# A change to a kernel

A Trainium2 kernel in Tile. Each change is traced through the code before it is run; then its result is given, and at the end why.

## The inputs

From the reference program:

~~~python
kernel_name = 'mk_adj_resnorm_d2_adj_512_c753b2'
def setup_inputs(seed: int = 0):
    np.random.seed(seed)
    _w = jnp.asarray
    def _rec_inputs():
        import jax
        import jax.numpy as jnp
        _gk = jax.random.key(seed)
        x = 7.22e-05 + 1 * jax.random.normal(jax.random.fold_in(_gk, 1), (128, 128, 512), jnp.float32)
        _w = (1.0 + jnp.arange(128, dtype=jnp.float32)) ** -0.5
        _w = _w / _w.mean()
        _pij = jnp.clip(0.03125 * _w[:, None] * _w[None, :], 0.0, 1.0)
        _a = jax.random.uniform(jax.random.fold_in(_gk, 2), (128, 128, 128)) < _pij
        adj = _a.astype(jnp.int32)
        return x, adj
    x, adj = _rec_inputs()
    def _L0_gnn_setup():
        import jax, jax.numpy as jnp
        import numpy as np
        EMBED_DIM = 512
        N_HEADS = 8
        HEAD_DIM = EMBED_DIM // N_HEADS
        NEG_INF = -1000000000.0
        key = jax.random.key(seed)
        ks = jax.random.split(key, 10)
        bs, n_agents = (64, 256)
        inputs = jax.random.normal(ks[0], (bs, n_agents, EMBED_DIM), dtype=jnp.float32)
        adj = jax.random.randint(ks[1], (bs, n_agents, n_agents), 0, 2, dtype=jnp.int32)
        s = 1.0 / np.sqrt(EMBED_DIM)
        Wq = jax.random.normal(ks[2], (EMBED_DIM, EMBED_DIM), dtype=jnp.float32) * s
        Wk = jax.random.normal(ks[3], (EMBED_DIM, EMBED_DIM), dtype=jnp.float32) * s
        Wv = jax.random.normal(ks[4], (EMBED_DIM, EMBED_DIM), dtype=jnp.float32) * s
        Wo = jax.random.normal(ks[5], (EMBED_DIM, EMBED_DIM), dtype=jnp.float32) * s
        bq = jnp.zeros((EMBED_DIM,), jnp.float32)
        bk = jnp.zeros((EMBED_DIM,), jnp.float32)
        bv = jnp.zeros((EMBED_DIM,), jnp.float32)
        bo = jnp.zeros((EMBED_DIM,), jnp.float32)
        return {'inputs': inputs, 'adj': adj, 'Wq': Wq, 'bq': bq, 'Wk': Wk, 'bk': bk, 'Wv': Wv, 'bv': bv, 'Wo': Wo, 'bo': bo}
    _L0_gnn_all = _L0_gnn_setup()
    _L0_gnn_in = {k: v for k, v in _L0_gnn_all.items() if k in ('Wq', 'bq', 'Wk', 'bk', 'Wv', 'bv', 'Wo', 'bo', )}
    del _L0_gnn_all
    def _L1_gnn_setup():
        import jax, jax.numpy as jnp
        import numpy as np
        ALPHA = 0.2
        def _leaky(x):
            return jnp.where(x >= 0, x, ALPHA * x)
        key = jax.random.key(seed)
        k1, k2, k3, k4 = jax.random.split(key, 4)
        B, N, F_in, F_out = (4, 2048, 512, 512)
        h = jax.random.normal(k1, (B, N, F_in), dtype=jnp.float32)
        W = jax.random.normal(k2, (F_in, F_out), dtype=jnp.float32) * 0.05
        a = jax.random.normal(k3, (2 * F_out, 1), dtype=jnp.float32) * 0.05
        adj = jax.random.randint(k4, (B, N, N), 0, 2, dtype=jnp.int32)
        return {'h': h, 'W': W, 'a': a, 'adj': adj}
    _L1_gnn_all = _L1_gnn_setup()
    _L1_gnn_in = {k: v for k, v in _L1_gnn_all.items() if k in ('W', 'a', )}
    del _L1_gnn_all
    return {
        "x": x,
        "adj": adj,
        "L0_gnn_Wq": _L0_gnn_in["Wq"],
        "L0_gnn_bq": _L0_gnn_in["bq"],
        "L0_gnn_Wk": _L0_gnn_in["Wk"],
        "L0_gnn_bk": _L0_gnn_in["bk"],
        "L0_gnn_Wv": _L0_gnn_in["Wv"],
        "L0_gnn_bv": _L0_gnn_in["bv"],
        "L0_gnn_Wo": _L0_gnn_in["Wo"],
        "L0_gnn_bo": _L0_gnn_in["bo"],
        "L1_gnn_W": _L1_gnn_in["W"],
        "L1_gnn_a": _L1_gnn_in["a"],
    }
~~~

## The kernel

This version passes the check below.

~~~python
from contextlib import ExitStack
import concourse.bass as bass
import concourse.tile as tile
from concourse import mybir
from concourse.masks import make_identity
from concourse._compat import with_exitstack
F32 = mybir.dt.float32
BF16 = mybir.dt.bfloat16
I32 = mybir.dt.int32
AF = mybir.ActivationFunctionType
ALU = mybir.AluOpType
AX = mybir.AxisListType
PSUM = bass.MemoryType.PSUM
H = 8
GROUP = 4
EPS = 1e-5
ALPHA = 0.2
BIG = -1e30
@with_exitstack
def kernel_body(
    ctx: ExitStack,
    tc: tile.TileContext,
    x: bass.AP,
    adj: bass.AP,
    Wq: bass.AP,
    bq: bass.AP,
    Wk: bass.AP,
    bk: bass.AP,
    Wv: bass.AP,
    bv: bass.AP,
    Wo: bass.AP,
    bo: bass.AP,
    W1: bass.AP,
    a1: bass.AP,
    out: bass.AP,
):
    nc = tc.nc
    B, P, D = x.shape
    assert P == 128 and B % GROUP == 0 and D == 4 * P
    NC = D // P
    HD = D // H
    HALF = D // 2
    QSCALE = 1.0 / float(HD) ** 0.5
    const = ctx.enter_context(tc.tile_pool(name="const", bufs=1))
    big = ctx.enter_context(tc.tile_pool(name="big", bufs=2))
    work = ctx.enter_context(tc.tile_pool(name="work", bufs=1))
    small = ctx.enter_context(tc.tile_pool(name="small", bufs=3))
    dram = ctx.enter_context(tc.tile_pool(name="dram", bufs=3, space=bass.MemoryType.DRAM))
    ps_mm = ctx.enter_context(tc.tile_pool(name="ps_mm", bufs=5, space=PSUM))
    ps_st = ctx.enter_context(tc.tile_pool(name="ps_st", bufs=1, space=PSUM))
    def psum(name):
        return ps_mm.tile([P, D], F32, name=name, tag="mm")
    ident = const.tile([P, P], F32, name="ident")
    make_identity(nc, ident)
    mhalf = const.tile([P, 1], F32, name="mhalf")
    nc.gpsimd.memset(mhalf, -0.5)
    b_rows = small.tile([2 * NC, P], F32, name="b_rows", tag="e", bufs=1)
    b_cols = const.tile([P, 2, NC], F32, name="b_cols")
    def turn_biases():
        p_b = psum("p_b")
        nc.tensor.transpose(p_b[:, : 2 * NC], b_rows, ident[: 2 * NC, : 2 * NC])
        nc.vector.tensor_scalar_mul(b_cols[:, 0, :], p_b[:, :NC], QSCALE)
        nc.vector.tensor_copy(b_cols[:, 1, :], p_b[:, NC : 2 * NC])
    def load_blocks(w, columns, queue, spread_rows=True, only=None):
        for o, t in enumerate(columns):
            if only not in (None, o):
                continue
            if spread_rows:
                rows = w.rearrange("(q k c i) (o f) -> o q i k c f", q=4, k=2, c=2, o=2)
                for q in range(4):
                    queue.dma_start(t[32 * q : 32 * q + 32, :, :, :HALF], rows[o, q])
            else:
                rows = w.rearrange("(k c p) (o f) -> o k p c f", k=2, c=2, o=2)
                for k in range(2):
                    queue.dma_start(t[:, k, :, :HALF], rows[o, k])
    PLACE = (0, 1, 3, 6, 2, 5, 4)
    def right_blocks(t):
        return [
            lambda: nc.vector.tensor_sub(t[2], t[2], t[0]),
            lambda: nc.vector.tensor_sub(t[5], t[3], t[2]),
            lambda: nc.vector.tensor_sub(t[4], t[5], t[0]),
            lambda: nc.vector.tensor_sub(t[6], t[1], t[5]),
        ]
    def places(w):
        return [w[:, n] for n in range(7)]
    def columns(w):
        return w[:, 0:2], w[:, 2:4]
    wq = const.tile([P, 7, 2, HALF], F32, name="wq")
    wk = const.tile([P, 7, 2, HALF], F32, name="wk")
    wo = const.tile([P, 7, 2, HALF], F32, name="wo")
    w1 = const.tile([P, 7, 2, HALF + 1], F32, name="w1")
    wv = dram.tile([7, P, 2, HALF], F32, name="wv", bufs=1)
    bias_rows = const.tile([96, D], BF16, name="bias_rows")
    nc.gpsimd.memset(bias_rows, 0.0)
    ones = const.tile([96, P], BF16, name="ones")
    nc.gpsimd.memset(ones, 1.0)
    def load_wv():
        tiles = [big.tile([P, 2, 2, HALF], F32, name="wv_t", tag="v", bufs=3) for _ in range(3)]
        tiles.append(work.tile([P, 2, 2, HALF], F32, name="wv_t", tag="paT"))
        t = [tiles[n // 2][:, n % 2] for n in range(7)]
        load_blocks(Wv, tiles[:2], nc.sync)
        def write(n):
            return lambda: nc.sync.dma_start(wv[n], t[PLACE[n]])
        ops = right_blocks(t)
        return [write(0)] + ops + [write(n) for n in (4, 5, 1, 6, 3, 2)]
    def load_bias():
        bo_b = work.tile([P, D], F32, name="bo_b", tag="y")
        nc.sync.dma_start(bo_b, bo.partition_broadcast(P))
        ops = [lambda: nc.vector.tensor_sub(bo_b[:, HALF:], bo_b[:, HALF:], bo_b[:, :HALF])]
        def part(n):
            def split():
                row = slice(32 * n, 32 * n + 1)
                part = work.tile([P, D], BF16, name="b_part", tag="z")
                nc.vector.tensor_copy(part, bo_b)
                nc.vector.tensor_copy(bias_rows[row, :], part[row, :])
                nc.vector.tensor_sub(bo_b, bo_b, part)
            return split
        return ops + [part(n) for n in range(3)]
    def load_w1():
        load_blocks(W1, columns(w1), nc.sync)
        a_b = work.tile([P, 2, D], F32, name="a_b", tag="x1T")
        nc.sync.dma_start(
            a_b.rearrange("p s f -> p (s f)"),
            a1.rearrange("f o -> (f o)").partition_broadcast(P),
        )
        sums = small.tile([P, 2, 2, 2, 2], F32, name="wa", bufs=1)
        def dots(k, o, c):
            def run():
                for s in range(2):
                    scr = work.tile([P, HALF], F32, name="wa_scr", tag="x1S")
                    nc.vector.scalar_tensor_tensor(
                        scr,
                        w1[:, 2 * o + k, c, :HALF],
                        1.0,
                        a_b[:, s, o * HALF : (o + 1) * HALF],
                        op0=ALU.mult,
                        op1=ALU.mult,
                        accum_out=sums[:, s, k, o, c : c + 1],
                    )
            return run
        def last_column(k, o):
            def run():
                for c in range(2):
                    nc.vector.tensor_add(
                        w1[:, 2 * o + k, c, HALF:],
                        sums[:, o, k, 0, c : c + 1],
                        sums[:, o, k, 1, c : c + 1],
                    )
            return run
        every = [(k, o) for k in range(2) for o in range(2)]
        ops = [dots(k, o, c) for k, o in every for c in range(2)]
        return ops + [last_column(k, o) for k, o in every] + right_blocks(places(w1))
    X, XT, XS, Q, K, V, MF, PA, OT, X1T, X1, WH, ATT = ({} for _ in range(13))
    def spread(src):
        z = work.tile([P, 4, P], F32, name="xz", bufs=3)
        block = src.rearrange("(a i) (q e) -> q i a e", i=32, q=4)
        for q in range(4):
            nc.sync.dma_start(z[32 * q : 32 * q + 32], block[q])
        return z
    def transpose_blocks(dst, z):
        nc.vector.transpose(
            dst.rearrange("p c (a i) -> p a c i", i=32),
            z.rearrange("p a (c i) -> p a c i", i=32),
        )
    def load_x(b):
        X[b] = spread(x[b])
    def load_residual(b):
        X1[b] = work.tile([P, D], F32, name="x1", bufs=7)
        nc.sync.dma_start(X1[b], x[b])
    def transpose_x(b):
        g, j = divmod(b, GROUP)
        if j == 0:
            XT[g] = big.tile([P, NC, GROUP * P], F32, name="xT")
        transpose_blocks(XT[g][:, :, j * P : (j + 1) * P], X.pop(b))
    def sum_x(g):
        sums = big.tile([P, 3, 2, 2 * P], F32, name="xS")
        XS[g], add = left_blocks(XT[g], sums)
        return add
    def left_blocks(xT, sums):
        xt = xT.rearrange("p (i c) (h t) -> p i h c t", i=2, h=2)
        a11, a12, a21, a22 = (xt[:, i, h] for h in range(2) for i in range(2))
        def add():
            nc.gpsimd.tensor_add(sums[:, 0], a21, a22)
            nc.gpsimd.tensor_sub(sums[:, 1], sums[:, 0], a11)
            nc.gpsimd.tensor_sub(sums[:, 2], a11, a21)
            nc.gpsimd.tensor_sub(a21, a12, sums[:, 1])
        return (a11, a12, a21, a22, sums[:, 0], sums[:, 1], sums[:, 2]), add
    def strassen(bank, multiply, read, add):
        p, t = {}, {}
        def p1():
            p["y"] = bank("y")
            multiply(p["y"], 0, True)
            t[0] = read("t0", p["y"], 0)
        def p5():
            p["w"] = bank("w")
            multiply(p["w"], 4, True)
        def p6():
            multiply(p["y"], 5, False)
            t[2] = read("t2", p["y"], 1)
        def p2():
            p["x"] = bank("x")
            multiply(p["x"], 1, True)
            add(0, 0, p["x"], t[0])
        def p7():
            multiply(p["y"], 6, False)
            t[3] = read("t3", p["y"], 1)
            add(1, 1, p["w"], t[3])
        def p4():
            multiply(p["y"], 3, False)
            add(1, 0, p["y"], None)
        def p3():
            multiply(p["w"], 2, False)
            add(0, 1, p["w"], t[2])
        return [p1, p5, p6, p2, p7, p4, p3]
    def copy_out(dst, p, o, bias):
        if bias is None:
            nc.scalar.copy(dst, p)
            return
        for m in range(2):
            col = bias[:, 2 * o + m : 2 * o + m + 1]
            nc.scalar.activation(dst[:, m, :], p[:, m, :], AF.Identity, bias=col)
    def group_product(g, turn, weight, out, transposed_out, bias=None):
        def bank(role):
            tag = "abc"[("ywx".index(role) - turn) % 3]
            return ps_st.tile([P, 2, 2 * P], F32, name=f"st_{role}", tag=tag)
        def multiply(p, n, start):
            w, xs = weight(n), XS[g][n]
            for m in range(2):
                cols = slice(m * P, (m + 1) * P)
                for kc in range(2):
                    lhs, rhs = xs[:, kc, cols], w[:, kc, :]
                    if transposed_out:
                        lhs, rhs = w[:, kc, cols], xs[:, kc, :]
                    nc.tensor.matmul(
                        p[:, m, :],
                        lhs,
                        rhs,
                        start=start and m == 0 and kc == 0,
                        stop=True,
                        skip_group_check=True,
                    )
        def read(name, p, o):
            t = work.tile([P, 2, 2 * P], F32, name=f"st_{name}")
            copy_out(t, p, o, bias)
            return t
        def add(h, o, p, t):
            if t is None:
                copy_out(out(h, o), p, o, bias)
            else:
                nc.vector.tensor_add(out(h, o), p, t)
        return strassen(bank, multiply, read, add)
    def products(g):
        for h in range(2):
            Q[g, h] = big.tile([P, NC, HALF], F32, name="qT", bufs=4)
            K[g, h] = big.tile([P, NC, HALF], F32, name="kT", bufs=3)
            V[g, h] = big.tile([P, 2, D], F32, name="v", bufs=3)
        def features_first(dst):
            return lambda h, o: dst[g, h][:, 2 * o : 2 * o + 2, :]
        def tokens_first(dst):
            return lambda h, o: dst[g, h][:, :, o * HALF : (o + 1) * HALF]
        ring, todo = {}, [0, 4, 5, 1, 6, 3, 2]
        def fetch():
            if todo:
                n = todo.pop(0)
                ring[n] = work.tile([P, 2, HALF], F32, name="wv_n", bufs=3)
                nc.sync.dma_start(ring[n], wv[n])
        chains = [
            group_product(g, 3 * g, lambda n: wq[:, PLACE[n]], features_first(Q), True, b_cols[:, 0, :]),
            group_product(g, 3 * g + 1, lambda n: wk[:, PLACE[n]], features_first(K), True),
            group_product(g, 3 * g + 2, ring.pop, tokens_first(V), False),
        ]
        def with_fetch(step, n=1):
            def run():
                step()
                for _ in range(n):
                    fetch()
            return run
        chains[1][0] = with_fetch(chains[1][0], 2)
        chains[2][0] = with_fetch(chains[2][0])
        chains[1][5] = with_fetch(chains[1][5])
        for n in (1, 2, 3):
            chains[2][n] = with_fetch(chains[2][n])
        order = [chains[0][n] for n in ((0, 3, 1, 2, 4) if g == 0 else range(5))]
        if g == 0:
            first = order[0]
            order[0] = lambda: (first(), other_half())
        order += [chains[1][0], *chains[0][5:], *chains[1][1:5]]
        order += [chains[2][0], chains[1][6], chains[1][5], *chains[2][1:5]]
        return order + chains[2][5:]
    def pair_product(xs, w, add, bias=None):
        width = w.shape[-1]
        def multiply(p, n, start):
            if start and bias is not None and n in (0, 4):
                cols = slice(0, HALF) if n == 0 else slice(HALF, D)
                nc.tensor.matmul(
                    p[:, :width], ones, bias[:, cols], start=True, stop=True, skip_group_check=True
                )
                start = False
            for kc in range(2):
                nc.tensor.matmul(
                    p[:, :width],
                    xs[n][:, kc, :],
                    w[:, PLACE[n], kc, :],
                    start=start and kc == 0,
                    stop=True,
                    skip_group_check=True,
                )
        def read_out(name, p, o):
            t = work.tile([P, HALF + 1], F32, name=f"pr_{name}")
            nc.scalar.copy(t[:, :width], p[:, :width])
            return t[:, :width]
        return strassen(
            lambda role: psum(f"p_{role}"),
            multiply,
            read_out,
            lambda h, o, p, t: add(h, o, p[:, :width], t),
        )
    def load_mask(b):
        MF[b] = small.tile([P, P], I32, name="adj", bufs=2)
        nc.sync.dma_start(MF[b], adj[b])
    def mask_float(b):
        a = MF[b]
        MF[b] = small.tile([P, P], F32, name="mf", bufs=9)
        nc.scalar.copy(MF[b], a)
    def mask(b):
        nc.vector.tensor_scalar(MF[b], MF[b], 0.0, BIG, ALU.is_le, ALU.mult)
    class Softmax:
        def __init__(self, b):
            self.b = b
            q, k = (a[b // GROUP, b % GROUP // 2] for a in (Q, K))
            cols = slice(b % 2 * P, (b % 2 + 1) * P)
            self.lg = [psum(f"lg{r}").rearrange("p (c k) -> p c k", c=NC) for r in range(2)]
            for c in range(NC):
                for r in range(2):
                    rows = slice(r * HD, (r + 1) * HD)
                    nc.tensor.matmul(
                        self.lg[r][:, c, :], q[rows, c, cols], k[rows, c, cols], start=True, stop=True
                    )
        def maxima(self):
            self.pa = work.tile([P, 4, H, 32], F32, name="pa")
            by_head = self.pa.rearrange("p b h k -> p h b k")
            mf = MF[self.b].rearrange("p (b k) -> p b k", b=4)
            for r in range(2):
                nc.vector.tensor_add(
                    by_head[:, r * NC : (r + 1) * NC],
                    self.lg[r].rearrange("p c (b k) -> p c b k", b=4),
                    mf.unsqueeze(1).to_broadcast([P, NC, 4, 32]),
                )
            self.nmax = small.tile([P, H], F32, name="nmax")
            nc.vector.tensor_reduce(self.nmax, by_head, AX.XY, ALU.max, negate=True)
            self.sums = small.tile([P, H], F32, name="sums")
            self.rs = small.tile([P, H], F32, name="rs")
        def exp(self, *heads):
            for h in heads:
                nc.scalar.activation(
                    self.pa[:, :, h, :],
                    self.pa[:, :, h, :],
                    AF.Exp,
                    bias=self.nmax[:, h : h + 1],
                    accum_out=self.sums[:, h : h + 1],
                )
        def reciprocals(self, half):
            heads = slice(half * NC, (half + 1) * NC)
            nc.vector.reciprocal(self.rs[:, heads], self.sums[:, heads])
        def divide(self, *heads):
            for h in heads:
                nc.scalar.activation(
                    self.pa[:, :, h, :], self.pa[:, :, h, :], AF.Copy, scale=self.rs[:, h : h + 1]
                )
        def spread(self):
            d = dram.tile([P, 4, H * 32], F32, name="pa_dram")
            nc.sync.dma_start(d, self.pa.rearrange("p b h k -> p b (h k)"))
            self.paz = work.tile([P, 4, H * 32], F32, name="paz")
            block = d.rearrange("(a i) b e -> b i a e", i=32)
            for k in range(4):
                nc.sync.dma_start(self.paz[32 * k : 32 * k + 32], block[k])
        def transpose(self):
            self.paT = work.tile([P, H, P], F32, name="paT")
            nc.vector.transpose(
                self.paT.rearrange("p h (a i) -> p a h i", i=32),
                self.paz.rearrange("p a (h k) -> p a h k", k=32),
            )
    def attend(sm):
        b = sm.b
        v = V[b // GROUP, b % GROUP // 2][:, b % 2, :]
        p = psum("p_oT").rearrange("p (c q) -> p c q", c=NC)
        for c in range(NC):
            for r in range(2):
                h = 2 * c + r
                nc.tensor.matmul(
                    p[r * HD : (r + 1) * HD, c, :],
                    v[:, h * HD : (h + 1) * HD],
                    sm.paT[:, r * NC + c, :],
                    start=True,
                    stop=True,
                )
        pair, h = divmod(b, 2)
        def copy():
            if h == 0:
                OT[pair] = work.tile([P, NC, 2 * P], F32, name="oT")
            for c in range(NC):
                nc.scalar.activation(
                    OT[pair][:, c, h * P : (h + 1) * P],
                    p[:, c, :],
                    AF.Identity,
                    bias=b_cols[:, 1, c : c + 1],
                )
            if h == 1:
                sums = work.tile([P, 3, 2, P], F32, name="oS")
                OT[pair], add = left_blocks(OT[pair], sums)
                add()
        return copy
    def norm_stats(src):
        st = small.tile([P, 6], F32, name="st")
        nc.vector.bn_stats(st, src)
        mv = small.tile([P, 2], F32, name="mv")
        nc.vector.bn_aggr(mv, st)
        with tc.high_priority(offset=400):
            ve = small.tile([P, 1], F32, name="ve")
            nc.gpsimd.tensor_scalar_add(ve, mv[:, 1:2], EPS)
            rstd = small.tile([P, 1], F32, name="rstd")
            nc.gpsimd.tensor_tensor(rstd, ve, mhalf, ALU.pow)
        return mv[:, 0:1], rstd
    def normalize(dst, stats):
        nc.vector.tensor_scalar(dst, dst, stats[0], stats[1], ALU.subtract, ALU.mult)
    def project_o(pair):
        y = {}
        def residual(b, o, src):
            dst = X1[b][:, o * HALF : (o + 1) * HALF] if o is not None else X1[b]
            nc.vector.scalar_tensor_tensor(dst, src, 0.0, dst, op0=ALU.max, op1=ALU.add)
        stats, d = {}, {}
        def store(h):
            b = 2 * pair + h
            normalize(X1[b], stats[h])
            d[h] = dram.tile([P, D], F32, name="x1_dram")
            nc.sync.dma_start(d[h], X1[b])
        def spread_both():
            store(0)
            for h in (1, 0):
                X[2 * pair + h, 1] = spread(d[h])
        def add(h, o, p, t):
            b = 2 * pair + h
            if h == 0:
                if o == 0:
                    y[0] = work.tile([P, D], F32, name="y")
                nc.vector.tensor_add(y[0][:, o * HALF : (o + 1) * HALF], p, t)
                if o == 1:
                    residual(b, None, y[0])
                    stats[0] = norm_stats(X1[b])
                    store(1)
                    later.append(spread_both)
            elif o == 1:
                nc.vector.tensor_add(t, p, t)
                residual(b, 1, t)
            else:
                residual(b, 0, p)
                stats[1] = norm_stats(X1[b])
        return pair_product(OT.pop(pair), wo, add, bias_rows)
    def transpose_x1(b):
        pair, h = divmod(b, 2)
        if h == 0:
            X1T[pair] = work.tile([P, NC, 2 * P], F32, name="x1T")
        transpose_blocks(X1T[pair][:, :, h * P : (h + 1) * P], X.pop((b, 1)))
        if h == 1:
            sums = work.tile([P, 3, 2, P], F32, name="x1S")
            X1T[pair], add = left_blocks(X1T[pair], sums)
            add()
    def project_w(pair):
        for h in range(2):
            WH[2 * pair + h] = work.tile([P, 2, HALF + 1], F32, name="wh", bufs=4)
        def add(h, o, p, t):
            dst = WH[2 * pair + h][:, o, :]
            if t is None:
                nc.scalar.copy(dst, p)
            else:
                nc.vector.tensor_add(dst, p, t)
        return pair_product(X1T.pop(pair), w1, add)
    class EdgeSoftmax:
        def __init__(self, b):
            self.b = b
            s = WH[b][:, :, HALF : HALF + 1]
            self.p = psum("p_e").rearrange("p (c k) -> p c k", c=NC)
            nc.tensor.transpose(self.p[:, 0, :], s[:, 0, :].to_broadcast([P, P]), ident)
            nc.tensor.transpose(self.p[:, 1, :], MF.pop(b), ident)
            self.e = small.tile([P, P], F32, name="e", bufs=1)
            nc.scalar.activation(self.e, self.p[:, 0, :], AF.Identity, bias=s[:, 1, :])
        def maxima(self):
            e = self.e
            nc.vector.scalar_tensor_tensor(e, e, ALPHA, e, op0=ALU.mult, op1=ALU.max)
            self.att = small.tile([P, P], F32, name="att", bufs=2)
            nc.vector.tensor_add(self.att, self.p[:, 1, :], e)
            self.nmax = small.tile([P, 1], F32, name="nmax1")
            nc.vector.tensor_reduce(self.nmax, self.att, AX.X, ALU.max, negate=True)
        def exp(self):
            self.total = small.tile([P, 1], F32, name="total")
            nc.scalar.activation(self.att, self.att, AF.Exp, bias=self.nmax, accum_out=self.total)
        def divide(self):
            rt = small.tile([P, 1], F32, name="rt")
            nc.vector.reciprocal(rt, self.total)
            nc.vector.tensor_scalar(self.att, self.att, rt, None, ALU.mult)
    class Finish:
        def __init__(self, edge):
            self.b = edge.b
            p = psum("p_h")
            wh = WH.pop(self.b)[:, :, :HALF]
            nc.tensor.matmul(
                p.rearrange("p (o f) -> p o f", o=2), edge.att, wh, start=True, stop=True
            )
            self.z = work.tile([P, D], F32, name="z")
            nc.scalar.copy(self.z, p)
        def residual(self):
            z = self.z
            nc.vector.scalar_tensor_tensor(z, z, ALPHA, z, op0=ALU.mult, op1=ALU.max)
            nc.vector.tensor_add(z, z, X1.pop(self.b))
        def stats(self):
            self.st = norm_stats(self.z)
        def store(self):
            normalize(self.z, self.st)
            nc.sync.dma_start(out[self.b], self.z)
    def on(b):
        return 0 <= b < B
    engines = {
        mybir.EngineType.PE,
        mybir.EngineType.DVE,
        mybir.EngineType.Activation,
        mybir.EngineType.SP,
        mybir.EngineType.Pool,
    }
    ctx.enter_context(tc.manual_schedule(engines=engines))
    class Nothing:
        def __getattr__(self, name):
            return lambda *args: None
    none = Nothing()
    group_steps = []
    later = []
    chores = []
    sm = fin = edge = none
    def x_turns(t):
        if t < 0:
            return {-3: (), -2: (4,), -1: (5, 6, 7)}[t]
        return [b for b in [(), (t + 7, t + 8), (t + 8,), (t + 8,)][t % GROUP] if on(b)]
    x_rows = [work.tile([P, 2, D], F32, name="x_rows", tag=tag) for tag in ("pa", "paz")]
    for b in range(2):
        nc.sync.dma_start(x_rows[0][:, b, :], x[b])
    nc.sync.dma_start(b_rows[:NC, :], bq.rearrange("(c p) -> c p", p=P))
    nc.sync.dma_start(b_rows[NC:, :], bv.rearrange("(c p) -> c p", p=P))
    load_blocks(Wq, columns(wq), nc.scalar, only=0)
    for b in range(2):
        nc.scalar.dma_start(x_rows[1][:, b, :], x[2 + b])
    load_blocks(Wq, columns(wq), nc.sync, only=1)
    load_blocks(Wk, columns(wk), nc.sync)
    XT[0] = big.tile([P, NC, GROUP * P], F32, name="xT")
    def order_features(b):
        rows = x_rows[b // 2][:, b % 2, :]
        turned = work.tile([P, D], F32, name="x_turned", tag="xz", bufs=3)
        nc.vector.tensor_copy(
            turned.rearrange("p (c q i) -> p c q i", q=4, c=4),
            rows.rearrange("p (q c i) -> p c q i", q=4, c=4),
        )
        return turned
    def transpose_rows(b, turned, copy):
        p = psum("p_x").rearrange("p (c k) -> p c k", c=NC)
        for c in range(NC):
            nc.tensor.transpose(p[:, c, :], turned[:, c * P : (c + 1) * P], ident)
        copy(XT[0][:, :, b * P : (b + 1) * P], p)
    def scale(n):
        nc.vector.tensor_scalar_mul(wq[:, n], wq[:, n], QSCALE)
    wq_sums = right_blocks(places(wq))
    turned = [order_features(b) for b in range(2)]
    transpose_rows(0, turned[0], nc.vector.tensor_copy)
    transpose_rows(1, turned[1], nc.scalar.copy)
    turn_biases()
    scale(0)
    scale(1)
    add_x = sum_x(0)
    def other_half():
        for b in (2, 3):
            transpose_rows(b, order_features(b), nc.scalar.copy)
        scale(2)
        wq_sums[0]()
        add_x()
        scale(3)
        for op in wq_sums[1:]:
            op()
    chores += right_blocks(places(wk)) + load_wv()
    for t in range(-3, B + 9):
        pair_steps = []
        if t % GROUP == 1 and on(t + 3):
            group_steps = products((t + 3) // GROUP)
        if t % 2 == 1 and on(t - 3):
            pair_steps = project_o((t - 3) // 2)
        if t % 2 == 0 and on(t - 6):
            pair_steps = project_w((t - 6) // 2)
        def group(n=1):
            for _ in range(min(n, len(group_steps))):
                group_steps.pop(0)()
            for _ in range(min(3 * n if t == -3 else n, len(chores))):
                chores.pop(0)()
        def pair(n=1):
            for _ in range(min(n, len(pair_steps))):
                pair_steps.pop(0)()
        if on(t + 1):
            load_mask(t + 1)
        if t == -1:
            load_blocks(Wo, columns(wo), nc.sync, spread_rows=False)
            late_chores = right_blocks(places(wo)) + load_bias()
        if t == 1:
            late_chores = load_w1()
        if t in (0, 2):
            chores += late_chores
        last, sm = sm, Softmax(t) if on(t) else none
        while later:
            later.pop(0)()
        if t < 3:
            sm.maxima()
            group(2)
            if on(t - 2):
                load_residual(t - 2)
            if t == 0 and on(GROUP):
                sum_x(1)()
            sm.exp(0, 1, 2, 3)
            last.transpose()
            group()
            sm.reciprocals(0)
            sm.exp(4, 5, 6, 7)
            sm.reciprocals(1)
            sm.divide(0, 1, 2)
            group()
            copy_o = attend(last) if last is not none else none.copy
            sm.divide(3, 4)
            copy_o()
            sm.divide(5, 6, 7)
            if on(t + 1):
                mask_float(t + 1)
        else:
            sm.maxima()
            group()
            edge = EdgeSoftmax(t - 7) if on(t - 7) else none
            fin.residual()
            if on(t - 2):
                load_residual(t - 2)
            edge.maxima()
            fin.stats()
            if t % GROUP == 0 and on(t + GROUP):
                sum_x(t // GROUP + 1)()
            pair()
            sm.exp(0, 1, 2, 3)
            edge.exp()
            pair()
            sm.exp(4, 5)
            last.transpose()
            group()
            sm.reciprocals(0)
            pair()
            sm.exp(6)
            fin.store()
            sm.exp(7)
            edge.divide()
            pair()
            sm.reciprocals(1)
            sm.divide(0, 1, 2, 3)
            group()
            sm.divide(4, 5)
            pair()
            sm.divide(6, 7)
            if on(t + 1):
                mask_float(t + 1)
            copy_o = attend(last) if last is not none else none.copy
            if t % 2 == 0:
                copy_o()
            group()
        sm.spread()
        for b in x_turns(t):
            transpose_x(b)
        for b in x_turns(t + 1):
            load_x(b)
        if on(t + 1):
            mask(t + 1)
        pair(2)
        if t % 2 == 1 and t >= 3:
            copy_o()
        if t % 2 == 0:
            for b in (t - 4, t - 3):
                if on(b):
                    transpose_x1(b)
        group(21 if t % GROUP == 0 else 1)
        fin = Finish(edge) if edge is not none else none
_INS = [
    "x",
    "adj",
    "L0_gnn_Wq",
    "L0_gnn_bq",
    "L0_gnn_Wk",
    "L0_gnn_bk",
    "L0_gnn_Wv",
    "L0_gnn_bv",
    "L0_gnn_Wo",
    "L0_gnn_bo",
    "L1_gnn_W",
    "L1_gnn_a",
]
def kernel(**inputs):
    import numpy as _np
    import concourse.bacc as _bacc
    from concourse.bass_utils import run_bass_kernel_spmd as _run
    nc = _bacc.Bacc("TRN2", target_bir_lowering=False, num_devices=1)
    arrays, args = {}, []
    for name in _INS:
        a = _np.ascontiguousarray(inputs[name])
        arrays[f"in_{name}_dram"] = a
        args.append(
            nc.dram_tensor(
                f"in_{name}_dram", a.shape, mybir.dt.from_np(a.dtype), kind="ExternalInput"
            ).ap()
        )
    shape = tuple(inputs["x"].shape)
    args.append(nc.dram_tensor("out_0_dram", shape, F32, kind="ExternalOutput").ap())
    with tile.TileContext(nc) as tc:
        kernel_body(tc, *args)
    r = _run(nc, [arrays], core_ids=[0])
    return r.results[0]["out_0_dram"]
~~~

## The check

Each version is built for the chip and then run in the instruction-level simulator with its race detector on. The run must end, and the outputs must be finite and agree with the reference within bounds. A version can fail by a data race, a semaphore race, a deadlock, NaN or inf, wrong values, a read of memory that it has not written, or a refusal by the build. The simulator fills memory that was never written with NaN and refuses most reads of bytes that still belong to an earlier tile. Tile gives a tile its slot at its first write; tiles of one tag take their slots in the order in which the code first writes them, while other ready work may be reordered; a deadlock over slots is found when the kernel is built. The race detector takes semaphore waits and drains, with what follows from them, as order. Queue order serves between TensorE's matmuls and transposes, except in the row-tile case below; on another engine it does not order a compute instruction's write after an earlier compute instruction's read, whatever the distance. It also counts as data races, when nothing orders them, two engines on one PSUM bank and 32-partition quadrant, reads included; two matmuls from different row tiles of one tiling mode into one bank and quadrant; and two Pool instructions in which different Q7 cores both read or both write the same 16 partitions, the cores being counted from each operand's start partition. A wait on an engine's compute instruction covers its earlier compute instructions. Most reads of SBUF or PSUM bytes last written under another tensor's name are refused, padding included.

## Change 1, to the kernel above

~~~diff
--- before.py
+++ after.py
@@ -287,7 +287,7 @@
         order += [chains[1][0], *chains[0][5:], *chains[1][1:5]]
         order += [chains[2][0], chains[1][6], chains[1][5], *chains[2][1:5]]
         return order + chains[2][5:]
-    def pair_product(xs, w, add, bias=None):
+    def pair_product(xs, w, add, bias=None, at_end=False):
         width = w.shape[-1]
         def multiply(p, n, start):
             if start and bias is not None and n in (0, 4):
@@ -306,11 +306,15 @@
                     skip_group_check=True,
                 )
         def read_out(name, p, o):
-            t = work.tile([P, HALF + 1], F32, name=f"pr_{name}")
+            t = work.tile([P, HALF + 1], F32, name=f"pr_{name}", tag=f"{'st' if at_end else 'pr'}_{name}")
             nc.scalar.copy(t[:, :width], p[:, :width])
             return t[:, :width]
+        def bank(role):
+            if not at_end:
+                return psum(f"p_{role}")
+            return ps_st.tile([P, D], F32, name=f"p_{role}", tag="abc"["ywx".index(role)])
         return strassen(
-            lambda role: psum(f"p_{role}"),
+            bank,
             multiply,
             read_out,
             lambda h, o, p, t: add(h, o, p[:, :width], t),
@@ -325,8 +329,8 @@
     def mask(b):
         nc.vector.tensor_scalar(MF[b], MF[b], 0.0, BIG, ALU.is_le, ALU.mult)
     class Softmax:
-        def __init__(self, b):
-            self.b = b
+        def __init__(self, b, spare=False):
+            self.b, self.spare = b, spare
             q, k = (a[b // GROUP, b % GROUP // 2] for a in (Q, K))
             cols = slice(b % 2 * P, (b % 2 + 1) * P)
             self.lg = [psum(f"lg{r}").rearrange("p (c k) -> p c k", c=NC) for r in range(2)]
@@ -336,8 +340,12 @@
                     nc.tensor.matmul(
                         self.lg[r][:, c, :], q[rows, c, cols], k[rows, c, cols], start=True, stop=True
                     )
+        def tile(self, shape, name, spare):
+            if self.spare:
+                return big.tile(shape, F32, name=name, tag=spare, bufs=4 if spare == "qT" else 2)
+            return work.tile(shape, F32, name=name)
         def maxima(self):
-            self.pa = work.tile([P, 4, H, 32], F32, name="pa")
+            self.pa = self.tile([P, 4, H, 32], "pa", "xT")
             by_head = self.pa.rearrange("p b h k -> p h b k")
             mf = MF[self.b].rearrange("p (b k) -> p b k", b=4)
             for r in range(2):
@@ -370,12 +378,12 @@
         def spread(self):
             d = dram.tile([P, 4, H * 32], F32, name="pa_dram")
             nc.sync.dma_start(d, self.pa.rearrange("p b h k -> p b (h k)"))
-            self.paz = work.tile([P, 4, H * 32], F32, name="paz")
+            self.paz = self.tile([P, 4, H * 32], "paz", "xS")
             block = d.rearrange("(a i) b e -> b i a e", i=32)
             for k in range(4):
                 nc.sync.dma_start(self.paz[32 * k : 32 * k + 32], block[k])
         def transpose(self):
-            self.paT = work.tile([P, H, P], F32, name="paT")
+            self.paT = self.tile([P, H, P], "paT", "qT")
             nc.vector.transpose(
                 self.paT.rearrange("p h (a i) -> p a h i", i=32),
                 self.paz.rearrange("p a (h k) -> p a h k", k=32),
@@ -397,7 +405,10 @@
         pair, h = divmod(b, 2)
         def copy():
             if h == 0:
-                OT[pair] = work.tile([P, NC, 2 * P], F32, name="oT")
+                if b == B - GROUP:
+                    OT[pair] = big.tile([P, NC, 2 * P], F32, name="oT", tag="kT", bufs=3)
+                else:
+                    OT[pair] = work.tile([P, NC, 2 * P], F32, name="oT")
             for c in range(NC):
                 nc.scalar.activation(
                     OT[pair][:, c, h * P : (h + 1) * P],
@@ -465,7 +476,7 @@
             sums = work.tile([P, 3, 2, P], F32, name="x1S")
             X1T[pair], add = left_blocks(X1T[pair], sums)
             add()
-    def project_w(pair):
+    def project_w(pair, at_end=False):
         for h in range(2):
             WH[2 * pair + h] = work.tile([P, 2, HALF + 1], F32, name="wh", bufs=4)
         def add(h, o, p, t):
@@ -474,15 +485,18 @@
                 nc.scalar.copy(dst, p)
             else:
                 nc.vector.tensor_add(dst, p, t)
-        return pair_product(X1T.pop(pair), w1, add)
+        return pair_product(X1T.pop(pair), w1, add, at_end=at_end)
     class EdgeSoftmax:
-        def __init__(self, b):
+        def __init__(self, b, spare=False):
             self.b = b
             s = WH[b][:, :, HALF : HALF + 1]
             self.p = psum("p_e").rearrange("p (c k) -> p c k", c=NC)
             nc.tensor.transpose(self.p[:, 0, :], s[:, 0, :].to_broadcast([P, P]), ident)
             nc.tensor.transpose(self.p[:, 1, :], MF.pop(b), ident)
-            self.e = small.tile([P, P], F32, name="e", bufs=1)
+            if spare:
+                self.e = work.tile([P, P], F32, name="e", tag="wv_n", bufs=3)
+            else:
+                self.e = small.tile([P, P], F32, name="e", bufs=1)
             nc.scalar.activation(self.e, self.p[:, 0, :], AF.Identity, bias=s[:, 1, :])
         def maxima(self):
             e = self.e
@@ -499,14 +513,17 @@
             nc.vector.reciprocal(rt, self.total)
             nc.vector.tensor_scalar(self.att, self.att, rt, None, ALU.mult)
     class Finish:
-        def __init__(self, edge):
+        def __init__(self, edge, spare=False):
             self.b = edge.b
             p = psum("p_h")
             wh = WH.pop(self.b)[:, :, :HALF]
             nc.tensor.matmul(
                 p.rearrange("p (o f) -> p o f", o=2), edge.att, wh, start=True, stop=True
             )
-            self.z = work.tile([P, D], F32, name="z")
+            if spare:
+                self.z = work.tile([P, D], F32, name="z", tag="wv_n", bufs=3)
+            else:
+                self.z = work.tile([P, D], F32, name="z")
             nc.scalar.copy(self.z, p)
         def residual(self):
             z = self.z
@@ -583,7 +600,8 @@
         for op in wq_sums[1:]:
             op()
     chores += right_blocks(places(wk)) + load_wv()
-    for t in range(-3, B + 9):
+    END = B - GROUP
+    for t in range(-3, END + 1):
         pair_steps = []
         if t % GROUP == 1 and on(t + 3):
             group_steps = products((t + 3) // GROUP)
@@ -601,6 +619,8 @@
                 pair_steps.pop(0)()
         if on(t + 1):
             load_mask(t + 1)
+        if t == END:
+            load_mask(END + 2)
         if t == -1:
             load_blocks(Wo, columns(wo), nc.sync, spread_rows=False)
             late_chores = right_blocks(places(wo)) + load_bias()
@@ -665,6 +685,9 @@
             sm.divide(6, 7)
             if on(t + 1):
                 mask_float(t + 1)
+            if t == END:
+                mask_float(END + 2)
+                load_mask(END + 3)
             copy_o = attend(last) if last is not none else none.copy
             if t % 2 == 0:
                 copy_o()
@@ -676,6 +699,8 @@
             load_x(b)
         if on(t + 1):
             mask(t + 1)
+        if t == END:
+            mask(END + 2)
         pair(2)
         if t % 2 == 1 and t >= 3:
             copy_o()
@@ -683,8 +708,194 @@
             for b in (t - 4, t - 3):
                 if on(b):
                     transpose_x1(b)
+        if t == END:
+            soft = {END: sm, END + 1: Softmax(END + 1, spare=True)}
         group(21 if t % GROUP == 0 else 1)
+        if t == END:
+            soft[END + 1].maxima()
         fin = Finish(edge) if edge is not none else none
+    def step(chain, n=1):
+        for _ in range(n):
+            if chain:
+                chain.pop(0)()
+    def chain_o(b):
+        return project_o(b // 2) if on(b) else []
+    def chain_w(b):
+        return project_w(b // 2, at_end=True) if on(b) else []
+    def edges(b):
+        return [EdgeSoftmax(b + n, spare=n == 1) if on(b) else none for n in range(2)]
+    def finish(edge, spare=False):
+        return Finish(edge, spare) if edge is not none else none
+    def stored():
+        while later:
+            later.pop(0)()
+    def transpose_both(b):
+        if on(b):
+            transpose_x1(b)
+            transpose_x1(b + 1)
+    E = END
+    load_residual(E - 1)
+    e0, e1 = edges(E - 6)
+    mask_float(E + 3)
+    o, w = chain_o(E - 2), chain_w(E - 4)
+    step(o, 2)
+    soft[E + 1].exp(0, 1, 2, 3)
+    soft[E].transpose()
+    copy = attend(soft[E])
+    fin.residual()
+    soft[E + 1].exp(4, 5)
+    copy()
+    step(w, 2)
+    soft[E + 1].exp(6, 7)
+    soft[E + 1].reciprocals(0)
+    e0.maxima()
+    e1.maxima()
+    soft[E + 1].reciprocals(1)
+    e0.exp()
+    e1.exp()
+    step(o, 2)
+    soft[E + 1].divide(0, 1, 2, 3)
+    fin.stats()
+    soft[E + 2] = Softmax(E + 2)
+    mask(E + 3)
+    step(w, 2)
+    e0.divide()
+    e1.divide()
+    soft[E + 1].divide(4, 5, 6, 7)
+    soft[E + 1].spread()
+    soft[E + 2].maxima()
+    fin.store()
+    step(o)
+    step(w)
+    soft[E + 2].exp(0, 1, 2, 3)
+    f0 = finish(e0)
+    step(o, 2)
+    soft[E + 2].exp(4, 5, 6, 7)
+    soft[E + 2].reciprocals(0)
+    soft[E + 2].reciprocals(1)
+    stored()
+    step(w, 2)
+    f1 = finish(e1, True)
+    soft[E + 1].transpose()
+    copy = attend(soft[E + 1])
+    soft[E + 3] = Softmax(E + 3, spare=True)
+    soft[E + 2].divide(0, 1, 2, 3)
+    copy()
+    soft[E + 2].divide(4, 5, 6, 7)
+    soft[E + 2].spread()
+    soft[E + 3].maxima()
+    f0.residual()
+    f0.stats()
+    load_residual(E)
+    e0, e1 = edges(E - 4)
+    o = chain_o(E)
+    step(o, 2)
+    f1.residual()
+    f0.store()
+    load_residual(E + 1)
+    soft[E + 3].exp(0, 1, 2, 3)
+    e0.maxima()
+    e1.maxima()
+    e0.exp()
+    e1.exp()
+    step(o, 2)
+    f1.stats()
+    soft[E + 3].exp(4, 5, 6, 7)
+    soft[E + 3].reciprocals(0)
+    soft[E + 3].reciprocals(1)
+    e0.divide()
+    e1.divide()
+    soft[E + 2].transpose()
+    copy = attend(soft[E + 2])
+    step(o)
+    soft[E + 3].divide(0, 1, 2, 3)
+    copy()
+    f1.store()
+    f0 = finish(e0)
+    step(o, 2)
+    soft[E + 3].divide(4, 5, 6, 7)
+    soft[E + 3].spread()
+    f1 = finish(e1, True)
+    stored()
+    transpose_both(E - 2)
+    f0.residual()
+    f0.stats()
+    w = chain_w(E - 2)
+    step(w, 2)
+    f1.residual()
+    f0.store()
+    f1.stats()
+    load_residual(E + 2)
+    load_residual(E + 3)
+    step(w, 2)
+    soft[E + 3].transpose()
+    f1.store()
+    step(w)
+    copy = attend(soft[E + 3])
+    copy()
+    step(w, 2)
+    e0, e1 = edges(E - 2)
+    o = chain_o(E + 2)
+    step(o, 2)
+    e0.maxima()
+    e1.maxima()
+    e0.exp()
+    e1.exp()
+    transpose_both(E)
+    step(o, 2)
+    e0.divide()
+    e1.divide()
+    f0 = finish(e0)
+    step(o)
+    f1 = finish(e1, True)
+    step(o, 2)
+    stored()
+    f0.residual()
+    f0.stats()
+    w = chain_w(E)
+    step(w, 2)
+    f1.residual()
+    f0.store()
+    f1.stats()
+    step(w, 2)
+    f1.store()
+    step(w, 3)
+    e0, e1 = edges(E)
+    e0.maxima()
+    e1.maxima()
+    e0.exp()
+    e1.exp()
+    transpose_both(E + 2)
+    e0.divide()
+    e1.divide()
+    w = chain_w(E + 2)
+    step(w, 2)
+    f0 = finish(e0)
+    step(w, 2)
+    f1 = finish(e1, True)
+    step(w)
+    f0.residual()
+    f0.stats()
+    step(w, 2)
+    e0, e1 = edges(E + 2)
+    e0.maxima()
+    e0.exp()
+    e1.maxima()
+    e1.exp()
+    f1.residual()
+    f0.store()
+    e0.divide()
+    f0 = finish(e0)
+    e1.divide()
+    f1.stats()
+    f1.store()
+    f1 = finish(e1, True)
+    f0.residual()
+    f0.stats()
+    f1.residual()
+    f0.store()
+    f1.stats()
+    f1.store()
 _INS = [
     "x",
     "adj",
~~~

### Trace

1. Hunks, in order.
- `pair_product` gains `at_end`. Scratch tag becomes `st_t*` instead of `pr_t*`, and banks become `ps_st` tags a/b/c instead of `mm`.
- `Softmax` gains `spare`: `pa` goes to tag `xT` (2 slots), `paz` to `xS` (2), `paT` to `qT` (4).
- `attend.copy`: `oT` of b=124 goes to `kT` (3).
- `project_w` passes `at_end`. `EdgeSoftmax` and `Finish` gain `spare`, which moves `e` and `z` to `wv_n` (3).
- The loop ends at t=END=124 instead of 136. Masks 126 and 127 load early, and Softmax(125) starts inside t=124.
- A hand-written tail covers blocks 117 to 127.

2. Sizes of borrowed slots, per partition. `pa` is 4*8*32*4 = 4096 B in an `xT` slot of 8192. `paz` is 4096 in `xS` of 6144. `paT` is 4096 in `qT` of 4096. `oT` is 4096 in `kT` of 4096. `pr_t*` is 257*4 = 1028 in `st_t*` of 2048. `z` is 2048 and `e` is 512 in `wv_n` of 2048. No tag grows. PSUM stays 5 + 3 = 8 banks, and a width of 257 fp32 stays inside one 2 KiB bank.

3. Are the group products finished before their buffers are borrowed? `products(31)` starts at t=121. There are 21 steps, and each t in 121..123 runs five `group` calls, giving 15. Those cover all of Q, all of K (ending `chains[1][6], chains[1][5]`) and `chains[2][0]`. At t=124 four calls and then `group(21)` finish V. `Softmax(END + 1)` precedes `group(21)` but reads only Q[31,0] and K[31,0], which are complete. `soft[END + 1].maxima()` follows `group(21)`. Fetches are 2+1+1+3 = 7, so `wv_n` is empty afterwards, and banks a/b/c are drained by the last `add`.

4. Borrowed slots. `pa`125 takes XT[30]'s place and `pa`127 takes XT[31]'s, or a returned one; XT[32] does not exist. `paz`125 and `paz`127 do the same in `xS`. `paT`125 needs a Q slot of group 30, last read by Softmax(121). `kT` holds K[30,1], K[31,0] and K[31,1]. K[30,1] was last read by Softmax(123), so `oT`62 gets a place. All of these readers stand earlier in the code.

5. Masks. `adj` has 2 slots. 125 and 126 load at the start of t=124, when 124 is already converted. `load_mask(END + 3)` follows the conversion of 125. `mf` has 9: after `EdgeSoftmax(117)` pops its own, 118..126 make exactly nine. `mask_float(E + 3)` follows `edges(E - 6)`, which popped 118 and 119, leaving 7 + 1. `mask(E + 3)` precedes `soft[E + 3].maxima()`, and `mask(END + 2)` precedes `soft[E + 2].maxima()`. Every mask is thresholded before use.

6. `mm` banks in the tail. `edges(118)` takes 2, `step(o, 2)` adds p_y and p_w for 4, and `attend(soft[E])` makes 5 of 5. `copy()` returns one, and both `maxima` calls return two. Softmax(126) then brings the count to 4, plus a p_x that its own `add` empties. `maxima` leaves 2, p_h makes 3, and p4/p3 leave 0. Softmax(127) with p_oT is 3. `edges(120)` plus o is 4, falling to 2 before `attend(soft[E + 2])`. Later stretches peak at 4. The w chains use a/b/c, each chain ended before the next: their steps sum 2+2+1+2, 2+2+1+2, 2+2+3 and 2+2+1+2, all 7.

7. o chains: 2+2+1+2 for each of pairs 61, 62 and 63. Pair 61 ends before `copy()` of 125 allocates `oS`. Work `oT`63 is first written in the copy of 126, after pair 61's chain; pair 62 lives in `kT`. `oS`63 comes at the copy of 127, after pair 62's seven steps. `OT.pop` finds each pair, because `copy()` of the odd block precedes `chain_o` every time.

8. `x1`, 7 slots. `load_residual(123)` makes 117..123, exactly 7, and 116 was popped at t=124. Block 124 loads after 118 is popped, 125 after 119, and 126 and 127 after 120 and 121. `residual` first touches X1[125] in p7 of pair 62, and its load stands before p6.

9. `xz`, 3 slots. The first `stored()` in the tail fills two with blocks 123 and 122. The second `stored()` loads 125 and 124 before `transpose_both(E - 2)` in code, which is four tiles for three slots. Is this a cycle? The blocked writes are SP DMAs. The releasing reads are DVE transposes of 122 and 123, whose data came by earlier SP DMAs. DVE work ahead of them includes `normalize(X1[124], ...)`, which needs no blocked DMA. `x1T` needs only the finished chain_w(120), and `x1S` likewise. So DVE reaches the transpose and frees the slot. The loop already has this shape at t%4==0: two `load_x` calls stand before two `transpose_x1` calls, also 4 against 3. Pair 63's `stored()` follows `transpose_both(E)`. The suspicion closes.

10. `x1T`, one slot: 61 is written after chain_w(120) ends, 62 after chain_w(122), 63 after chain_w(124). Each `transpose_both` precedes its `chain_w`, so no pop misses. `wh`, 4 slots: 118 and 119 plus 120 and 121 make 4, and later pairs follow `finish` of earlier ones or make at most 4.

11. `att`, 2 slots: both `finish` calls of a pair precede the next pair's `maxima`. `z`, 1 slot: `fin.store()` precedes `finish(118)`, and each `f0.store()` precedes the next `f0 = finish(e0)`. `wv_n`: one `e` and at most one `z` at a time. `mv`/`rstd`, 3 slots: the most is stats[1] and stats[0] of one o chain, or one Finish. `nmax`, `sums` and `rs` hold at most two unfinished Softmaxes.

12. Work `pa`: 124's is read out by its spread before 126's `maxima`. `paz`124 is read by `soft[E].transpose()` before 126 spreads. `paT`124 is read by `attend` before 126's. Softmaxes 125 and 127 sit in other tags.

13. Accumulation and bank sharing. At-end chains keep `start` on p1, p5 and p2 only, and each owns its whole bank. The Trainium skill's PSUM page says the first such matmul clears written bits for the entire bank and quadrants, and no other live group shares those banks. The 64-row matmuls of `Softmax` write lg0 and lg1 in separate banks, and a bank changes tile only after another engine's read has been waited for.

14. Names. The tail binds `o`, `w`, `copy`, `step` and `E`. The helpers that use `o`, `w`, `copy` or `step` take them as parameters or locals, so no closure changes. The method `Softmax.tile` does not shadow the module name in any body. Operands are SBUF for Pool; `oT` in `kT` is SBUF.

15. Outputs. `fin` is 117; f0 is 118, 120, 122, 124, 126; f1 is 119, 121, 123, 125, 127. Each gets residual, stats and store once, in that order. Group work and `later` are both drained.

16. Forecast. No fault was found. The riskiest new access is the `xz` write of block 124 ahead of `transpose_both(E - 2)`, which closes because `transpose_blocks` runs on DVE and needs nothing from the blocked DMAs. The tightest counts are `mf` at nine, `mm` at five and `x1` at seven, and all fit exactly. The version should pass.

Verdict before the run: it passes the check (chance of passing: 90 in 100).

### Result

The version passed the check. It also gave the right result on a Trainium2 chip.

## Why change 1 passed

A near version deadlocked:

~~~text
DeadlockException: Deadlock detected!
Tile oT_24113 (needed by I-24114, InstActivation from kernel.py::410) is waiting for a slot of tag 'oT' (without tag= or offset=, a tile's tag is its name) of pool 'work' (bufs=1); all of that tag's slots are held by oT_23838.
Tile lg1_24166 (needed by I-24168, InstMatmult from kernel.py::340) is waiting for a slot of tag 'mm' of pool 'ps_mm' (bufs=5); all of that tag's slots are held by lg0_24165, p_oT_24100, p_w_24090, p_x_24148, p_y_24084.
If the tiles on a line above must be live at the same time, raise bufs= for their tag or give some of them another tag.
  line 926, in kernel: with tile.TileContext(nc) as tc:
~~~

From that version to this one:

~~~diff
--- before.py
+++ after.py
@@ -406,5 +406,8 @@
         def copy():
             if h == 0:
-                OT[pair] = work.tile([P, NC, 2 * P], F32, name="oT")
+                if b == B - GROUP:
+                    OT[pair] = big.tile([P, NC, 2 * P], F32, name="oT", tag="kT", bufs=3)
+                else:
+                    OT[pair] = work.tile([P, NC, 2 * P], F32, name="oT")
             for c in range(NC):
                 nc.scalar.activation(
~~~

The tight spot is the tail's first `copy()`, for block 124. It stands after only `step(o, 2)` of pair 61's chain, so five steps still follow, and three of them (`p2`, `p4`, `p3`) read pair 61's `oT`; the other two read `oS`. The `oT` tag in `work` has one slot. The line that keeps it right is `OT[pair] = big.tile([P, NC, 2 * P], F32, name="oT", tag="kT", bufs=3)`. The 4096-byte tile takes the place of K[30,1], last read by Softmax(123). Pair 63's `oT` then uses the `work` slot, after pair 61's seven steps.

The near version lacks that branch. Its message shows oT_24113 waiting for `oT`, held by oT_23838, likely pair 61's. The activation I-24114 blocks the manually ordered scalar queue. The exps of block 125's heads 6 and 7 queue behind it, and the vector instructions from `soft[E + 1].reciprocals(1)` on wait for them. `p_oT` cannot be emptied, and `p_x` likely stays held because its reader is behind those vector instructions. With `p_w`, `p_y` and `lg0` that makes five `mm` banks, so lg1_24166 of Softmax(126) waits. Pair 61's remaining matmuls, which would release its `oT`, come after it on the tensor queue, and the cycle closes.

The rule, from the message and the printed code: for a one-slot tag, the slot's releasing reads must not stand, by queue order or by what they wait for, behind the instruction that waits for it.

The trace in hindsight. The forecast was right. Steps 4 and 7 decided it: K[30,1] gives up a `kT` place, and "pair 62 lives in `kT`". Step 7 did not spell out that `copy()` of 124 stands with five steps of pair 61 outstanding, and step 16 named `xz` as the riskiest access instead. Step 6's count of five banks fits the message, where all five are held once the scalar queue stalls. The pass settles the `xz` doubt of step 9 for the build: four tiles over three slots, with `transpose_both(E - 2)` written after the loads, make no cycle.

To carry over. When a manually ordered tail moves a block's copy ahead of the rest of an earlier pair's chain, list for each one-slot tag the reads still to come after the new tile's first write. If any of them stand behind that write, in a manually ordered queue or through what waits for it, give the new tile another slot whose readers do not, or keep the copy after them.
